# A change to a kernel

A Trainium2 kernel in Tile. Each change is traced through the code before it is run; then its result is given, and at the end why.

## The inputs

From the reference program:

~~~python
kernel_name = 'mk_seq_postln_d4_jaxref_r4_6b13e6'
~~~

The reference program's inputs, by name, type and shape:

~~~text
L0_attn_x: float32 [2, 1024, 1024]
L0_attn_Wqk_w: float32 [256, 1024]
L0_attn_Wqk_b: float32 [256]
L0_attn_Wv_w: float32 [128, 1024]
L0_attn_Wv_b: float32 [128]
L0_attn_Wo_w: float32 [1024, 128]
L0_attn_Wo_b: float32 [1024]
L0_ffn_up: float32 [16, 64, 256]
L0_ffn_down: float32 [16, 256, 64]
L0_ffn_perm: int32 [1024]
L1_attn_conv_w: float32 [3, 1024, 768]
L1_attn_conv_b: float32 [768]
L1_attn_wq: float32 [256, 16, 64]
L1_attn_bq: float32 [16, 64]
L1_attn_wk: float32 [256, 16, 64]
L1_attn_bk: float32 [16, 64]
L1_attn_wv: float32 [256, 16, 64]
L1_attn_bv: float32 [16, 64]
L1_attn_wo: float32 [16, 64, 256]
L1_attn_bo: float32 [256]
L1_attn_proj_w: float32 [256, 1024]
L1_attn_proj_b: float32 [1024]
L1_ffn_weight: float32 [1024, 1024]
L1_ffn_bias: float32 [1024]
L1_ffn_gate_w: float32 [8, 1024]
L1_ffn_in_channel_scale: float32 [8, 1024]
L1_ffn_out_channel_scale: float32 [8, 1024]
L2_attn_in_proj_w: float32 [1024, 4096]
L2_attn_conv_w: float32 [2048, 4]
L2_attn_conv_b: float32 [2048]
L2_attn_x_proj_w: float32 [96, 2048]
L2_attn_dt_proj_w: float32 [2048, 64]
L2_attn_dt_bias: float32 [2048]
L2_attn_A_log: float32 [2048, 16]
L2_attn_D_param: float32 [2048]
L2_attn_out_proj_w: float32 [1024, 2048]
L2_attn_dt_ln_w: float32 [64]
L2_attn_B_ln_w: float32 [16]
L2_attn_C_ln_w: float32 [16]
L2_ffn_w_packed: int32 [1024, 512]
L2_ffn_w_scales: float32 [1024, 8]
L2_ffn_perm: int32 [1024]
L2_ffn_bias: float32 [1024]
L3_attn_Wqkv: float32 [1024, 768]
L3_attn_bqkv: float32 [768]
L3_attn_Wo: float32 [256, 1024]
L3_attn_bo: float32 [1024]
L3_ffn_base_W: float32 [1024, 1024]
L3_ffn_base_b: float32 [1024]
L3_ffn_router_W: float32 [15, 1024]
L3_ffn_router_b: float32 [15]
L3_ffn_A: float32 [8, 16, 1024]
L3_ffn_B: float32 [8, 1024, 16]
L3_ffn_expert_map: int32 [15]
~~~

## The kernel

This version passes the check below. Parts that the changes do not touch are left out, as marked.

~~~python
import math
from contextlib import ExitStack
import concourse.bass as bass
import concourse.tile as tile
from concourse import mybir
from concourse.masks import make_identity
F = mybir.dt.float32
I = mybir.dt.int32
R = mybir.dt.float32r
AF = mybir.ActivationFunctionType
ALU = mybir.AluOpType
AX = mybir.AxisListType
PSUM = bass.MemoryType.PSUM
DRAM = bass.MemoryType.DRAM
P = 128
B = 2
S = 1024
D = 1024
NT = S // P
KD = D // P
HALF = 512
class Net:
    def __init__(self, ctx, tc, ins, out):
        self.tc, self.nc, self.i, self.out = tc, tc.nc, ins, out
        nc = self.nc
        self.const = ctx.enter_context(tc.tile_pool(name="const", bufs=1))
        self.wp = ctx.enter_context(tc.tile_pool(name="wp", bufs=10))
        self.bp = ctx.enter_context(tc.tile_pool(name="bp", bufs=2))
        self.sp = ctx.enter_context(tc.tile_pool(name="sp", bufs=3))
        self.pp = ctx.enter_context(tc.tile_pool(name="pp", bufs=8, space=PSUM))
        self.dp = ctx.enter_context(tc.tile_pool(name="dp", bufs=1, space=DRAM))
        self.count = 0
        self.evacs = 0
        c = self.const
        self.x = c.tile([P, NT, D], F, name="x")
        self.xT = c.tile([P, KD, S + 2], F, name="xT")
        nc.gpsimd.memset(self.xT[:, :, 0:1], 0.0)
        nc.gpsimd.memset(self.xT[:, :, S + 1 : S + 2], 0.0)
        self.ident = c.tile([P, P], F, name="ident")
        make_identity(nc, self.ident)
        self.eps5 = c.tile([P, 1], F, name="eps5")
        nc.gpsimd.memset(self.eps5, 1e-5)
        self.eps6 = c.tile([P, 1], F, name="eps6")
        nc.gpsimd.memset(self.eps6, 1e-6)
    def nm(self, s):
        self.count += 1
        return f"{s}_{self.count}"
    def ps(self):
        return self.pp.tile([P, HALF], F, tag="ps", name=self.nm("ps"))
    def small(self, shape, tag, dtype=F):
        return self.sp.tile(shape, dtype, tag=tag, name=self.nm(tag))
    def w(self, src=None, rows=P):
        t = self.wp.tile([P, 1024], F, tag="w", name=self.nm("w"))
        if src is not None:
            n = src.shape[-1]
            self.nc.sync.dma_start(t[:rows, :n], src)
        return t
    def param(self, pool, name, shape, dtype=F):
        t = pool.tile(shape, dtype, name=self.nm(name))
        self.nc.sync.dma_start(t, self.i[name])
        return t
    def row(self, name):
        t = self.bp.tile([P, D], F, tag="row", name=self.nm("row"))
        self.nc.sync.dma_start(t, self.i[name].partition_broadcast(P))
        return t
    def evac(self, out, in_):
        self.evacs += 1
        if self.evacs % 2:
            self.nc.vector.tensor_copy(out, in_)
        else:
            self.nc.scalar.copy(out, in_)
    def mm(self, out, pairs):
        n = len(pairs)
        for j, (lhsT, rhs) in enumerate(pairs):
            self.nc.tensor.matmul(out, lhsT, rhs, start=j == 0, stop=j == n - 1)
    def xcols(self, k, t0, n):
        return self.xT[:, k, 1 + t0 : 1 + t0 + n]
    def load_x(self, b):
        for tt in range(NT):
            self.nc.sync.dma_start(self.x[:, tt, :], self.i["x"][b, tt * P : (tt + 1) * P, :])
            self.to_xT(tt)
    def to_xT(self, tt):
        nc = self.nc
        for g in range(2):
            p = self.ps()
            for j in range(4):
                k = 4 * g + j
                nc.tensor.transpose(p[:, j * P : (j + 1) * P], self.x[:, tt, k * P : (k + 1) * P], self.ident)
            self.evac(
                self.xT[:, 4 * g : 4 * g + 4, 1 + tt * P : 1 + (tt + 1) * P],
                p.rearrange("p (k t) -> p k t", k=4),
            )
    def add_row(self, row):
        for tt in range(NT):
            self.nc.gpsimd.tensor_tensor(self.x[:, tt, :], self.x[:, tt, :], row, ALU.add)
    def add_x(self, tt, half, p):
        xs = self.x[:, tt, half * HALF : (half + 1) * HALF]
        self.nc.vector.tensor_tensor(xs, xs, p, ALU.add)
    def ln(self, tt):
        nc = self.nc
        st = self.small([P, 2, 6], "st")
        for h in range(2):
            nc.vector.bn_stats(st[:, h, :], self.x[:, tt, h * HALF : (h + 1) * HALF])
        mv = self.small([P, 2], "mv")
        nc.vector.bn_aggr(mv, st.rearrange("p a b -> p (a b)"))
        sd = self.small([P, 1], "sd")
        nc.scalar.activation(sd, mv[:, 1:2], AF.Sqrt, bias=self.eps5)
        rs = self.small([P, 1], "rs")
        nc.vector.reciprocal(rs, sd)
        nc.vector.tensor_scalar(self.x[:, tt, :], self.x[:, tt, :], mv[:, 0:1], rs, ALU.subtract, ALU.mult)
    def softmax_rows(self, t, shape, tag):
        nc = self.nc
        p, a, n = shape
        m = self.small([p, a], tag + "m")
        nc.vector.tensor_reduce(m, t, AX.X, ALU.max)
        nc.vector.tensor_tensor(t, t, m.unsqueeze(2).to_broadcast(shape), ALU.subtract)
        nc.scalar.activation(t, t, AF.Exp)
        s = self.small([p, a], tag + "s")
        nc.vector.tensor_reduce(s, t, AX.X, ALU.add)
        r = self.small([p, a], tag + "r")
        nc.vector.reciprocal(r, s)
        nc.vector.tensor_tensor(t, t, r.unsqueeze(2).to_broadcast(shape), ALU.mult)
    def l0_attn(self, b):
# ... lines 124 to 126 left out
        row = self.row("l0_bo")
        self.add_row(row)
        with self.tc.tile_pool(name=self.nm("l0a"), bufs=1) as lp, self.tc.tile_pool(name=self.nm("l0pt"), bufs=2) as ptp:
            bias = self.param(lp, "l0_bqkv", [P, 3])
            qT = lp.tile([P, 2, S], F, name=self.nm("qT"))
            kT = lp.tile([P, 2, S], F, name=self.nm("kT"))
            v = lp.tile([P, NT, 8, 32], F, name=self.nm("v"))
            ao = lp.tile([P, NT, P], F, name=self.nm("ao"))
# ... lines 135 to 138 left out
            nmax = [lp.tile([P, P], F, name=self.nm("nmax")) for _ in range(4)]
            for t in nmax:
                nc.gpsimd.memset(t, 0.0)
            for th in range(2):
                ts = slice(th * HALF, (th + 1) * HALF)
                for s, dst in ((0, qT), (1, kT), (2, v)):
# ... lines 145 to 148 left out
                    st = ptp.tile([P, HALF], F, tag="st", bufs=4, name=self.nm("st"))
# ... lines 150 to 161 left out
            for th in range(2):
# ... lines 163 to 186 left out
                for g in range(2):
                    po = self.ps()
                    for kt in range(NT):
# ... lines 190 to 199 left out
                        pt = ptp.tile([P, 4, HALF], F, tag="pt", bufs=3, name=self.nm("pt"))
# ... lines 201 to 210 left out
                    oT = ptp.tile([P, HALF], F, tag="oT", name=self.nm("oT"))
# ... lines 212 to 218 left out
                    on = ptp.tile([P, 16, 16], F, tag="on", name=self.nm("on"))
# ... lines 220 to 231 left out
                for tt in range(4 * th, 4 * th + 4):
                    p = self.ps()
                    nc.tensor.transpose(p[:, :P], ao[:, tt, :], self.ident)
                    aoT = ptp.tile([P, P], F, tag="aoT", name=self.nm("aoT"))
# ... lines 236 to 242 left out
    def l0_ffn(self, b):
# ... lines 244 to 246 left out
        xd = self.dp.tile([D, S], F, name=self.nm("xd"))
        yd = self.dp.tile([D, S], F, name=self.nm("yd"))
        with self.tc.tile_pool(name=self.nm("l0f"), bufs=1) as lp, self.tc.tile_pool(name=self.nm("l0g"), bufs=2) as gp:
# ... lines 250 to 252 left out
            for j in range(KD):
                t = lp.tile([P, S], F, tag="t", bufs=9, name=self.nm("t"))
# ... lines 255 to 257 left out
                o = gp.tile([P, S], F, tag="o", name=self.nm("o"))
                for th in range(2):
                    po = self.ps()
                    gl = gp.tile([P, 2, 2, HALF], F, tag="g", bufs=3, name=self.nm("g"))
# ... lines 262 to 292 left out
            for k in range(KD):
                t = lp.tile([P, S], F, tag="t", bufs=9, name=self.nm("t"))
# ... lines 295 to 306 left out
    def l1_attn(self, b):
        nc, i = self.nc, self.i
        row = self.row("l1_projb")
        self.add_row(row)
        with self.tc.tile_pool(name=self.nm("l1a"), bufs=1) as lp, self.tc.tile_pool(name=self.nm("l1s"), bufs=2) as spool:
# ... lines 312 to 315 left out
            mask = lp.tile([P, P], F, name=self.nm("mask"))
# ... lines 317 to 321 left out
            qkv = lp.tile([P, 6, S], F, name=self.nm("qkv"))
# ... lines 323 to 337 left out
            for th in range(2):
                ts = slice(th * HALF, (th + 1) * HALF)
                qh = lp.tile([P, 8, HALF], F, tag="qh", name=self.nm("qh"))
                kh = lp.tile([P, 8, HALF], F, tag="kh", name=self.nm("kh"))
                vh = lp.tile([P, 4, D], F, tag="vh", name=self.nm("vh"))
# ... lines 343 to 387 left out
                o2 = spool.tile([P, 2, HALF], F, tag="o2", bufs=1, name=self.nm("o2"))
# ... lines 389 to 412 left out
    def l1_softmax(self, p, mask, spool):
        nc = self.nc
        s = spool.tile([P, 4, P], F, tag="s", bufs=4, name=self.nm("s"))
# ... lines 416 to 418 left out
        nm = self.small([P, 4], "l1m")
        nc.vector.tensor_reduce(nm, s, AX.X, ALU.max, negate=True)
# ... lines 421 to 431 left out
        pt = spool.tile([P, HALF], F, tag="pt", bufs=4, name=self.nm("pt"))
        nc.vector.tensor_copy(pt, p)
        return pt
    def l1_ffn(self, b):
        nc, i = self.nc, self.i
        row = self.row("l1_fb")
        self.add_row(row)
        with self.tc.tile_pool(name=self.nm("l1f"), bufs=1) as lp, self.tc.tile_pool(name=self.nm("l1t"), bufs=2) as tp:
# ... lines 440 to 442 left out
            ws = lp.tile([P, KD, D], R, name=self.nm("ws"))
# ... lines 444 to 449 left out
            rt = lp.tile([P, NT, 8], F, name=self.nm("rt"))
            nc.vector.tensor_copy(rt, p[:, :64].rearrange("p (t e) -> p t e", e=8))
            self.softmax_rows(rt, [P, NT, 8], "l1f")
            rT = lp.tile([8, S], F, name=self.nm("rT"))
# ... lines 454 to 458 left out
            for th in range(2):
                hi = lp.tile([P, KD, HALF], R, tag="hi", name=self.nm("hi"))
                lo = lp.tile([P, KD, HALF], R, tag="lo", name=self.nm("lo"))
                for k in range(KD):
                    p = self.ps()
                    nc.tensor.matmul(
                        p, ics[:, k * P : (k + 1) * P], rT[:, th * HALF : (th + 1) * HALF], start=True, stop=True
                    )
                    xs = self.xcols(k, th * HALF, HALF)
                    nc.vector.tensor_tensor(xs, xs, p, ALU.mult)
                    nc.scalar.copy(hi[:, k, :], xs)
                    nc.vector.tensor_tensor(lo[:, k, :], xs, hi[:, k, :].bitcast(F), ALU.subtract)
                for q in range(4):
                    tt = 4 * th + q
                    for nh in range(2):
                        ns = slice(nh * HALF, (nh + 1) * HALF)
                        p = self.ps()
                        nc.tensor.matmul(p, rT[:, tt * P : (tt + 1) * P], ocs[:, ns], start=True, stop=True)
                        os = tp.tile([P, HALF], F, tag="os", name=self.nm("os"))
                        nc.scalar.copy(os, p)
                        p = self.ps()
                        self.mm(
                            p, [(t[:, k, q * P : (q + 1) * P], ws[:, k, ns]) for k in range(KD) for t in (hi, lo)]
                        )
                        nc.vector.tensor_tensor(os, os, p, ALU.mult)
                        self.add_x(tt, nh, os)
                    self.ln(tt)
                    self.to_xT(tt)
    def l2_attn(self, b):
        nc, i = self.nc, self.i
        NCH, N, R, T = 16, 16, 64, 256
        bcd = self.dp.tile([2 * N, S], F, name=self.nm("bcd"))
        with (
            self.tc.tile_pool(name=self.nm("l2a"), bufs=1) as lp,
            self.tc.tile_pool(name=self.nm("l2bc"), bufs=9) as bcp,
            self.tc.tile_pool(name=self.nm("l2t"), bufs=2) as tp,
        ):
            cw = self.param(lp, "l2_convw", [P, NCH, 4])
            cb = self.param(lp, "l2_convb", [P, NCH])
            dtb = self.param(lp, "l2_dtb", [P, NCH])
            dpar = self.param(lp, "l2_D", [P, NCH])
            A = self.param(lp, "l2_Alog", [P, NCH, N])
            nc.scalar.activation(A, A, AF.Exp)
            nc.vector.tensor_scalar(A, A, -1.0, None, ALU.mult)
            lnw = lp.tile([P, R + 2 * N], F, name=self.nm("lnw"))
            nc.sync.dma_start(lnw, i["l2_lnw"].partition_broadcast(P))
            hist = lp.tile([P, NCH, 3], F, name=self.nm("hist"))
            nc.gpsimd.memset(hist, 0.0)
            hst = lp.tile([P, NCH, N], F, name=self.nm("hst"))
            nc.gpsimd.memset(hst, 0.0)
            for u in range(2):
                u0 = u * HALF
                xc = lp.tile([P, NCH, HALF], F, tag="xc", name=self.nm("xc"))
                for c in range(NCH):
                    w = self.w(i["l2_in"][c])
                    p = self.ps()
                    self.mm(p, [(w[:, k * P : (k + 1) * P], self.xcols(k, u0, HALF)) for k in range(KD)])
                    xp = tp.tile([P, HALF + 3], F, tag="xp", name=self.nm("xp"))
                    nc.gpsimd.tensor_copy(xp[:, 0:3], hist[:, c, :])
                    nc.scalar.copy(xp[:, 3:], p)
                    nc.gpsimd.tensor_copy(hist[:, c, :], xp[:, HALF:])
                    acc = xc[:, c, :]
                    nc.vector.tensor_scalar(
                        acc, xp[:, 0:HALF], cw[:, c, 0:1], cb[:, c : c + 1], ALU.mult, ALU.add
                    )
                    for k in range(1, 4):
                        nc.vector.scalar_tensor_tensor(
                            acc, xp[:, k : k + HALF], cw[:, c, k : k + 1], acc, ALU.mult, ALU.add
                        )
                    nc.scalar.activation(acc, acc, AF.Silu)
                wx = [self.w(i["l2_xp"][j]) for j in range(2)]
                pT = self.ps()
                NF = R + 2 * N
                for tt in range(4):
                    p = self.ps()
                    self.mm(
                        p[:, :NF],
                        [
                            (xc[:, c, tt * P : (tt + 1) * P], wx[c // 8][:, (c % 8) * NF : (c % 8 + 1) * NF])
                            for c in range(NCH)
                        ],
                    )
                    pn = tp.tile([P, NF], F, tag="pn", name=self.nm("pn"))
                    nc.scalar.activation(pn, p[:, :NF], AF.Square)
                    ss = self.small([P, 3], "ss")
                    for j, (lo, n) in enumerate(((0, R), (R, N), (R + N, N))):
                        nc.vector.tensor_reduce(ss[:, j : j + 1], pn[:, lo : lo + n], AX.X, ALU.add)
                    nc.scalar.activation(ss[:, 0:1], ss[:, 0:1], AF.Sqrt, bias=self.eps6, scale=1.0 / R)
                    last = nc.scalar.activation(ss[:, 1:3], ss[:, 1:3], AF.Sqrt, bias=self.eps6, scale=1.0 / N)
                    rr = self.small([P, 3], "rr")
                    nc.vector.reciprocal(rr, ss)
                    for j, (lo, n) in enumerate(((0, R), (R, N), (R + N, N))):
                        nc.vector.scalar_tensor_tensor(
                            pn[:, lo : lo + n], p[:, lo : lo + n], rr[:, j : j + 1], lnw[:, lo : lo + n], ALU.mult, ALU.mult
                        )
                    nc.tensor.transpose(pT[:NF, tt * P : (tt + 1) * P], pn, self.ident)
                dbc = lp.tile([NF, HALF], F, tag="dbc", name=self.nm("dbc"))
                nc.vector.tensor_copy(dbc, pT[:NF, :])
                nc.gpsimd.dma_start(bcd[:, u0 : u0 + HALF], dbc[R:NF, :])
                wd = [self.w(i["l2_dtw"][j], R) for j in range(2)]
                with self.tc.issue_after(last.ins):
                    table = nc.scalar.preload_act_table_set("natural_log_exp_and_others")
                for s in range(2):
                    l0 = s * T
                    t0 = u0 + l0
                    bc = []
                    for j in range(8):
                        t = bcp.tile([P, 4, T], F, tag="bc", name=self.nm("bc"))
                        nc.gpsimd.dma_start(t, bcd[4 * j : 4 * j + 4, t0 : t0 + T].partition_broadcast(P))
                        bc.append(t)
                    for c in range(NCH):
                        self.l2_chunk(
                            c, t0, xc[:, c, l0 : l0 + T], dbc[0:R, l0 : l0 + T], wd, bc, hst, A, dtb, dpar, tp, table
                        )
                for nh in range(2):
                    acc = [self.ps() for _ in range(4)]
                    for c2 in range(NCH // 2):
                        w = self.w(i["l2_out"][nh, c2])
                        for cc in range(2):
                            c = 2 * c2 + cc
                            for tt in range(4):
                                nc.tensor.matmul(
                                    acc[tt],
                                    xc[:, c, tt * P : (tt + 1) * P],
                                    w[:, cc * HALF : (cc + 1) * HALF],
                                    start=c == 0,
                                    stop=c == NCH - 1,
                                )
                    for tt in range(4):
                        self.add_x(4 * u + tt, nh, acc[tt])
                for tt in range(4):
                    self.ln(4 * u + tt)
                    self.to_xT(4 * u + tt)
    def l2_chunk(self, c, t0, xc, dtr, wd, bc, hst, A, dtb, dpar, tp, table):
        nc, i = self.nc, self.i
        T, R = 256, 64
        def tmp(tag, bufs=1):
            return tp.tile([P, T], F, tag=tag, bufs=bufs, name=self.nm(tag))
        p = self.ps()
        nc.tensor.matmul(p[:, :T], wd[c // 8][:R, (c % 8) * P : (c % 8 + 1) * P], dtr, start=True, stop=True)
        e = tmp("e")
        with self.tc.issue_after(table.ins):
            nc.scalar.activation(e, p[:, :T], AF.Abs, bias=dtb[:, c : c + 1])
        nc.scalar.activation(e, e, AF.Exp, scale=-1.0)
        dt = tmp("dt", 2)
        nc.vector.tensor_scalar(dt, p[:, :T], dtb[:, c : c + 1], 0.0, ALU.add, ALU.max)
        one = tmp("one")
        nc.gpsimd.tensor_scalar(one, e, 1.0, None, ALU.add)
        lg = tmp("lg")
        nc.scalar.activation(lg, one, AF.Ln)
        nc.gpsimd.tensor_scalar(one, one, 1.0, None, ALU.subtract)
        nc.gpsimd.tensor_tensor(e, e, one, ALU.subtract)
        nc.gpsimd.tensor_tensor(lg, lg, e, ALU.add)
        nc.vector.tensor_tensor(dt, dt, lg, ALU.add)
        dtx = tmp("dtx", 2)
        nc.vector.tensor_tensor(dtx, dt, xc, ALU.mult)
        w = self.w(i["l2_in"][16 + c])
        pz = self.ps()
        self.mm(pz[:, :T], [(w[:, k * P : (k + 1) * P], self.xcols(k, t0, T)) for k in range(KD)])
        sz = tmp("sz")
        nc.scalar.activation(sz, pz[:, :T], AF.Exp, scale=-1.0)
        nc.vector.tensor_scalar(sz, sz, 3e38, 1.0, ALU.min, ALU.add)
        nc.vector.reciprocal(sz, sz)
        nc.vector.tensor_tensor(sz, sz, pz[:, :T], ALU.mult)
        py = self.ps()
        for j in range(4):
            dA = self.w().rearrange("p (n t) -> p n t", n=4)
            h = self.w().rearrange("p (n t) -> p n t", n=4)
            for n in range(4):
                nc.scalar.activation(dA[:, n, :], dt, AF.Exp, scale=A[:, c, 4 * j + n : 4 * j + n + 1])
            nc.vector.tensor_tensor(h, bc[j], dtx.unsqueeze(1).to_broadcast([P, 4, T]), ALU.mult)
            for n in range(4):
                nc.vector.tensor_tensor_scan(
                    h[:, n, :], dA[:, n, :], h[:, n, :], hst[:, c, 4 * j + n : 4 * j + n + 1], ALU.mult, ALU.add
                )
            nc.gpsimd.tensor_copy(hst[:, c, 4 * j : 4 * j + 4], h[:, :, T - 1])
            nc.vector.tensor_tensor(dA, h, bc[4 + j], ALU.mult)
            for n in range(4):
                nc.tensor.matmul(
                    py[:, :T], self.ident, dA[:, n, :], start=j == 0 and n == 0, stop=j == 3 and n == 3
                )
        nc.vector.scalar_tensor_tensor(xc, xc, dpar[:, c : c + 1], py[:, :T], ALU.mult, ALU.add)
        nc.vector.tensor_tensor(xc, xc, sz, ALU.mult)
    def l2_dequant(self):
        nc, i = self.nc, self.i
        self.wq = self.dp.tile([D, D], F, name="wq")
        with self.tc.tile_pool(name="deq", bufs=1) as lp:
            idx = self.param(lp, "l2_perm", [P, 4, 2], I)
            for c in range(4):
                sc = self.w()
                for g in range(2):
                    nc.sync.dma_start(
                        sc[64 * g : 64 * g + 64, :], i["l2_scales"][2 * c + g].partition_broadcast(64)
                    )
                pk = lp.tile([P, D], I, tag="pk", name=self.nm("pk"))
                nc.sync.dma_start(pk, i["l2_packed"][c * P : (c + 1) * P, :])
                for s in range(2):
                    q = lp.tile([P, D], I, tag="q", name=self.nm("q"))
                    if s == 0:
                        nc.vector.tensor_scalar(q, pk, 15, None, ALU.bitwise_and)
                    else:
                        nc.vector.tensor_scalar(q, pk, 4, 15, ALU.logical_shift_right, ALU.bitwise_and)
                    f = self.w()
                    nc.vector.scalar_tensor_tensor(f, q, 8.0, sc, ALU.subtract, ALU.mult)
                    nc.gpsimd.indirect_dma_start(
                        out=self.wq[:],
                        out_offset=bass.IndirectOffsetOnAxis(ap=idx[:, c, s : s + 1], axis=0),
                        in_=f,
                        in_offset=None,
                    )
    def l2_ffn(self, b):
        row = self.row("l2_fb")
        self.add_row(row)
        wt = [self.w(self.wq[k * P : (k + 1) * P, :]) for k in range(KD)]
        for tt in range(NT):
            for nh in range(2):
                p = self.ps()
                self.mm(p, [(self.xcols(k, tt * P, P), wt[k][:, nh * HALF : (nh + 1) * HALF]) for k in range(KD)])
                self.add_x(tt, nh, p)
            self.ln(tt)
            self.to_xT(tt)
    def l3_attn(self, b):
        nc, i = self.nc, self.i
        row = self.row("l3_bo")
        self.add_row(row)
        wt = [self.w(i["l3_wqkv"][k]) for k in range(KD)]
        with self.tc.tile_pool(name=self.nm("l3a"), bufs=1) as lp, self.tc.tile_pool(name=self.nm("l3p"), bufs=2) as tp:
            bqk = self.param(lp, "l3_bqk", [P, 4])
            bv = lp.tile([P, 256], F, name=self.nm("bv"))
            nc.sync.dma_start(bv, i["l3_bv"].partition_broadcast(P))
            qk = lp.tile([P, 4, S], F, name=self.nm("qk"))
            v = lp.tile([P, NT, 256], F, name=self.nm("v"))
# ... lines 691 to 704 left out
            for th in range(2):
                pt = lp.tile([P, NT, HALF], F, tag="pt", bufs=2, name=self.nm("pt"))
                rinv = lp.tile([P, 4], F, tag="rinv", bufs=2, name=self.nm("rinv"))
                for q in range(4):
# ... lines 709 to 722 left out
                    pr = tp.tile([P, S], F, tag="pr", name=self.nm("pr"))
# ... lines 724 to 738 left out
                oT = tp.tile([P, 2, HALF], F, tag="oT", bufs=1, name=self.nm("oT"))
# ... lines 740 to 755 left out
    def l3_ffn(self, b):
        nc, i = self.nc, self.i
        NR = 15
        row = self.row("l3_fb")
        self.add_row(row)
        with self.tc.tile_pool(name=self.nm("l3f"), bufs=1) as lp:
            rw = self.param(lp, "l3_rw", [P, KD, NR])
            rb = lp.tile([P, NR], F, name=self.nm("rb"))
            nc.sync.dma_start(rb, i["l3_rb"].partition_broadcast(P))
            mp = self.param(lp, "l3_map", [NR, 1], I)
            mf = lp.tile([NR, 1], F, name=self.nm("mf"))
            nc.vector.tensor_copy(mf, mp)
            ei = lp.tile([NR, 8, 16], I, name=self.nm("ei"))
            nc.gpsimd.iota(ei, pattern=[[1, 8], [0, 16]], base=0, channel_multiplier=0)
            oh = lp.tile([NR, P], F, name=self.nm("oh"))
            nc.vector.tensor_copy(oh, ei.rearrange("p a b -> p (a b)"))
            nc.vector.tensor_scalar(oh, oh, mf, None, ALU.is_equal)
            before = lp.tile([P, NR, NR], F, name=self.nm("before"))
# ... lines 774 to 781 left out
            pr = lp.tile([P, NT, NR], F, name=self.nm("pr"))
# ... lines 783 to 792 left out
            gt = lp.tile(sh, F, name=self.nm("gt"))
            eq = lp.tile(sh, F, name=self.nm("eq"))
            for tt in range(NT):
                nc.vector.tensor_tensor(gt[:, tt], other[:, tt], own[:, tt], ALU.is_gt)
                nc.vector.tensor_tensor(eq[:, tt], other[:, tt], own[:, tt], ALU.is_equal)
                nc.vector.tensor_tensor(eq[:, tt], eq[:, tt], before, ALU.mult)
                nc.vector.tensor_tensor(gt[:, tt], gt[:, tt], eq[:, tt], ALU.add)
            rank = lp.tile([P, NT, NR], F, name=self.nm("rank"))
            nc.vector.tensor_reduce(rank, gt, AX.X, ALU.add)
            nc.vector.scalar_tensor_tensor(pr, rank, 7.5, pr, ALU.is_lt, ALU.mult)
            prT = lp.tile([NR, S], F, name=self.nm("prT"))
            for th in range(2):
                p = self.ps()
                for j in range(4):
                    nc.tensor.transpose(p[:NR, j * P : (j + 1) * P], pr[:, 4 * th + j, :], self.ident)
                nc.vector.tensor_copy(prT[:, th * HALF : (th + 1) * HALF], p[:NR, :])
            wa = self.w(i["l3_A"])
            hT = lp.tile([P, S], F, name=self.nm("hT"))
            for th in range(2):
                ts = slice(th * HALF, (th + 1) * HALF)
                p = self.ps()
                self.mm(p, [(wa[:, k * P : (k + 1) * P], self.xcols(k, th * HALF, HALF)) for k in range(KD)])
                nc.scalar.mul(hT[:, ts], p, 2.0)
                p = self.ps()
                nc.tensor.matmul(p, oh, prT[:, ts], start=True, stop=True)
                nc.vector.tensor_tensor(hT[:, ts], hT[:, ts], p, ALU.mult)
            wt = [self.w(i["l3_fw"][k]) for k in range(KD)]
            wb = self.w(i["l3_B"])
            for tt in range(NT):
                for nh in range(2):
                    ns = slice(nh * HALF, (nh + 1) * HALF)
                    p = self.ps()
                    self.mm(
                        p,
                        [(self.xcols(k, tt * P, P), wt[k][:, ns]) for k in range(KD)]
                        + [(hT[:, tt * P : (tt + 1) * P], wb[:, ns])],
                    )
                    self.add_x(tt, nh, p)
                self.ln(tt)
                nc.sync.dma_start(self.out[b, tt * P : (tt + 1) * P, :], self.x[:, tt, :])
def net_kernel(tc, ins, out):
    with ExitStack() as ctx:
        net = Net(ctx, tc, ins, out)
        for b in range(B):
            net.load_x(b)
# ... lines 838 to 845 left out
def layouts(g):
    import numpy as np
    c = np.ascontiguousarray
    def rows(w, per):
        k, n = w.shape
        return c(w.reshape(k // (per * P), per, P, n).transpose(0, 2, 1, 3).reshape(-1, P, per * n))
    def cols(v):
        return c(v.reshape(-1, P).T)
    o = {"x": c(g("L0_attn_x"))}
    w = g("L0_attn_Wqk_w").reshape(P, 2, D)
    bias = g("L0_attn_Wqk_b").reshape(P, 2)
# ... lines 857 to 863 left out
    o["l0_perm"] = cols(g("L0_ffn_perm"))
    cw = g("L1_attn_conv_w").reshape(3, KD, P, 6, P)
    o["l1_conv"] = c(cw.transpose(3, 0, 2, 1, 4).reshape(6, 3, P, 1024))
    o["l1_convb"] = cols(g("L1_attn_conv_b"))
    for n in "qkv":
        o[f"l1_w{n}"] = rows(g(f"L1_attn_w{n}").reshape(256, 1024), 1)
    o["l1_bq"] = cols(g("L1_attn_bq").reshape(-1))
    o["l1_bk"] = cols(g("L1_attn_bk").reshape(-1))
    o["l1_bv"] = c(g("L1_attn_bv").reshape(-1))
    o["l1_wo"] = rows(g("L1_attn_wo").reshape(1024, 256), 4)
    o["l1_bo"] = cols(g("L1_attn_bo"))
    o["l1_proj"] = rows(g("L1_attn_proj_w"), 1)
    o["l1_projb"] = c(g("L1_attn_proj_b"))
    o["l1_fw"] = rows(g("L1_ffn_weight").T, 1)
    o["l1_fb"] = c(g("L1_ffn_bias"))
    o["l1_gate"] = rows(g("L1_ffn_gate_w").T, 8)[0].reshape(P, KD, 8)
    o["l1_ics"] = c(g("L1_ffn_in_channel_scale"))
    o["l1_ocs"] = c(g("L1_ffn_out_channel_scale"))
    w = g("L2_attn_in_proj_w").reshape(KD, P, 32, P)
    o["l2_in"] = c(w.transpose(2, 1, 0, 3).reshape(32, P, 1024))
    o["l2_convw"] = c(g("L2_attn_conv_w").reshape(16, P, 4).transpose(1, 0, 2))
    o["l2_convb"] = cols(g("L2_attn_conv_b"))
    o["l2_xp"] = rows(g("L2_attn_x_proj_w").T, 8)
    o["l2_dtw"] = c(g("L2_attn_dt_proj_w").T.reshape(64, 2, 1024).transpose(1, 0, 2))
    o["l2_dtb"] = cols(g("L2_attn_dt_bias"))
    o["l2_Alog"] = c(g("L2_attn_A_log").reshape(16, P, 16).transpose(1, 0, 2))
    o["l2_D"] = cols(g("L2_attn_D_param"))
    w = g("L2_attn_out_proj_w").T.reshape(8, 2, P, 2, HALF)
    o["l2_out"] = c(w.transpose(3, 0, 2, 1, 4).reshape(2, 8, P, 1024))
    o["l2_lnw"] = np.concatenate([g("L2_attn_dt_ln_w"), g("L2_attn_B_ln_w"), g("L2_attn_C_ln_w")])
    o["l2_packed"] = c(g("L2_ffn_w_packed").T)
    o["l2_scales"] = c(g("L2_ffn_w_scales").T)
    o["l2_perm"] = c(g("L2_ffn_perm").reshape(4, P, 2).transpose(1, 0, 2))
    o["l2_fb"] = c(g("L2_ffn_bias"))
    o["l3_wqkv"] = rows(g("L3_attn_Wqkv"), 1)
    o["l3_bqk"] = cols(g("L3_attn_bqkv")[:512])
    o["l3_bv"] = c(g("L3_attn_bqkv")[512:])
    o["l3_wo"] = rows(g("L3_attn_Wo"), 1)
    o["l3_bo"] = c(g("L3_attn_bo"))
    o["l3_fw"] = rows(g("L3_ffn_base_W").T, 1)
    o["l3_fb"] = c(g("L3_ffn_base_b"))
    o["l3_rw"] = rows(g("L3_ffn_router_W").T, 8)[0].reshape(P, KD, 15)
    o["l3_rb"] = c(g("L3_ffn_router_b"))
    o["l3_A"] = rows(g("L3_ffn_A").reshape(P, D).T, 8)[0]
    o["l3_B"] = c(g("L3_ffn_B").transpose(0, 2, 1).reshape(P, 1024))
    o["l3_map"] = c(g("L3_ffn_expert_map").reshape(15, 1))
    return o
def kernel(**inputs):
    import numpy as np
    import concourse.bacc as bacc
    from concourse.bass_utils import run_bass_kernel_spmd
    arrays = layouts(lambda name: np.asarray(inputs[name]))
    nc = bacc.Bacc("TRN2", target_bir_lowering=False, num_devices=1)
    ins = {
        name: nc.dram_tensor(name, a.shape, mybir.dt.from_np(a.dtype), kind="ExternalInput").ap()
        for name, a in arrays.items()
    }
    out = nc.dram_tensor("out", (B, S, D), F, kind="ExternalOutput").ap()
# ... lines 922 to 926 left out
~~~

## The check

Each version is built for the chip and then run in the instruction-level simulator with its race detector on. The run must end, and the outputs must be finite and agree with the reference within bounds. A version can fail by a data race, a semaphore race, a deadlock, NaN or inf, wrong values, a read of memory that it has not written, or a refusal by the build. The simulator fills memory that was never written with NaN and refuses most reads of bytes that still belong to an earlier tile. Tile gives a tile its slot at its first write; tiles of one tag take their slots in the order in which the code first writes them, while other ready work may be reordered; a deadlock over slots is found when the kernel is built.

## Change 1, to the kernel above

~~~diff
--- before.py
+++ after.py
@@ -19,12 +19,13 @@
 NT = S // P
 KD = D // P
 HALF = 512
+WB = 8
 class Net:
     def __init__(self, ctx, tc, ins, out):
         self.tc, self.nc, self.i, self.out = tc, tc.nc, ins, out
         nc = self.nc
         self.const = ctx.enter_context(tc.tile_pool(name="const", bufs=1))
-        self.wp = ctx.enter_context(tc.tile_pool(name="wp", bufs=10))
+        self.wp = ctx.enter_context(tc.tile_pool(name="wp", bufs=WB))
         self.bp = ctx.enter_context(tc.tile_pool(name="bp", bufs=2))
         self.sp = ctx.enter_context(tc.tile_pool(name="sp", bufs=3))
         self.pp = ctx.enter_context(tc.tile_pool(name="pp", bufs=8, space=PSUM))
@@ -42,6 +43,10 @@
         nc.gpsimd.memset(self.eps5, 1e-5)
         self.eps6 = c.tile([P, 1], F, name="eps6")
         nc.gpsimd.memset(self.eps6, 1e-6)
+        self.one = c.tile([P, 1], F, name="one")
+        nc.gpsimd.memset(self.one, 1.0)
+        self.sel = c.tile([P, 4, 32], F, name="sel")
+        nc.sync.dma_start(self.sel, self.i["l2_sel"])
     def nm(self, s):
         self.count += 1
         return f"{s}_{self.count}"
@@ -486,100 +491,164 @@
                     self.to_xT(tt)
     def l2_attn(self, b):
         nc, i = self.nc, self.i
-        NCH, N, R, T = 16, 16, 64, 256
-        bcd = self.dp.tile([2 * N, S], F, name=self.nm("bcd"))
+        NCH, N, NR = 16, 16, 64
+        NF = NR + 2 * N
         with (
             self.tc.tile_pool(name=self.nm("l2a"), bufs=1) as lp,
-            self.tc.tile_pool(name=self.nm("l2bc"), bufs=9) as bcp,
+            self.tc.tile_pool(name=self.nm("l2q"), bufs=3) as qp,
             self.tc.tile_pool(name=self.nm("l2t"), bufs=2) as tp,
         ):
             cw = self.param(lp, "l2_convw", [P, NCH, 4])
             cb = self.param(lp, "l2_convb", [P, NCH])
             dtb = self.param(lp, "l2_dtb", [P, NCH])
             dpar = self.param(lp, "l2_D", [P, NCH])
-            A = self.param(lp, "l2_Alog", [P, NCH, N])
+            A = self.param(lp, "l2_Alog", [P, NCH * N])
             nc.scalar.activation(A, A, AF.Exp)
             nc.vector.tensor_scalar(A, A, -1.0, None, ALU.mult)
-            lnw = lp.tile([P, R + 2 * N], F, name=self.nm("lnw"))
+            lnw = lp.tile([P, NF], F, name=self.nm("lnw"))
             nc.sync.dma_start(lnw, i["l2_lnw"].partition_broadcast(P))
+            wx = lp.tile([P, NCH * NF], F, name=self.nm("wx"))
+            for j in range(2):
+                nc.sync.dma_start(wx[:, j * 8 * NF : (j + 1) * 8 * NF], i["l2_xp"][j])
+            wd = [self.w(i["l2_dtw"][j], NR) for j in range(2)]
             hist = lp.tile([P, NCH, 3], F, name=self.nm("hist"))
             nc.gpsimd.memset(hist, 0.0)
-            hst = lp.tile([P, NCH, N], F, name=self.nm("hst"))
-            nc.gpsimd.memset(hst, 0.0)
-            for u in range(2):
+            hst = lp.tile([P, NCH * N], F, name=self.nm("hst"))
+            def tmp(tag, bufs=2, n=HALF):
+                return tp.tile([P, n], F, tag=tag, bufs=bufs, name=self.nm(tag))
+            def dram(tag, n=HALF):
+                return [self.dp.tile([P, n], F, name=self.nm(tag)) for _ in range(NCH)]
+            xcd, szd, ddd, yd = [[dram(t, n) for _ in range(2)] for t, n in
+                                 (("xcd", HALF), ("szd", HALF), ("ddd", 2 * HALF), ("yd", HALF))]
+            px = {}
+            def l2_in(u, c):
                 u0 = u * HALF
-                xc = lp.tile([P, NCH, HALF], F, tag="xc", name=self.nm("xc"))
-                for c in range(NCH):
-                    w = self.w(i["l2_in"][c])
-                    p = self.ps()
-                    self.mm(p, [(w[:, k * P : (k + 1) * P], self.xcols(k, u0, HALF)) for k in range(KD)])
-                    xp = tp.tile([P, HALF + 3], F, tag="xp", name=self.nm("xp"))
-                    nc.gpsimd.tensor_copy(xp[:, 0:3], hist[:, c, :])
-                    nc.scalar.copy(xp[:, 3:], p)
-                    nc.gpsimd.tensor_copy(hist[:, c, :], xp[:, HALF:])
-                    acc = xc[:, c, :]
-                    nc.vector.tensor_scalar(
-                        acc, xp[:, 0:HALF], cw[:, c, 0:1], cb[:, c : c + 1], ALU.mult, ALU.add
-                    )
-                    for k in range(1, 4):
+                w = self.w(i["l2_in"][c])
+                p = self.ps()
+                self.mm(p, [(w[:, k * P : (k + 1) * P], self.xcols(k, u0, HALF)) for k in range(KD)])
+                xp = tmp("xp", n=HALF + 3)
+                nc.gpsimd.tensor_copy(xp[:, 0:3], hist[:, c, :])
+                nc.scalar.copy(xp[:, 3:], p)
+                nc.gpsimd.tensor_copy(hist[:, c, :], xp[:, HALF:])
+                w = self.w(i["l2_in"][16 + c])
+                p = self.ps()
+                self.mm(p, [(w[:, k * P : (k + 1) * P], self.xcols(k, u0, HALF)) for k in range(KD)])
+                acc = tmp("xo")
+                nc.scalar.activation(acc, xp[:, 0:HALF], AF.Identity, scale=cw[:, c, 0:1], bias=cb[:, c : c + 1])
+                for k in range(1, 4):
+                    nc.vector.scalar_tensor_tensor(
+                        acc, xp[:, k : k + HALF], cw[:, c, k : k + 1], acc, ALU.mult, ALU.add
+                    )
+                nc.scalar.activation(acc, acc, AF.Silu)
+                nc.sync.dma_start(xcd[u][c][:], acc)
+                sz = tmp("zo")
+                nc.scalar.activation(sz, p, AF.Silu)
+                nc.sync.dma_start(szd[u][c][:], sz)
+                if c == 0:
+                    px[u] = self.ps()
+                nc.tensor.matmul(
+                    px[u][:NF, :], wx[:, c * NF : (c + 1) * NF], acc, start=c == 0, stop=c == NCH - 1
+                )
+            def l2_norm(u):
+                raw = tmp("xo")
+                nc.scalar.copy(raw[:NF, :], px[u][:NF, :])
+                p = self.ps()
+                for tt in range(4):
+                    nc.tensor.transpose(
+                        p[:, tt * NF : (tt + 1) * NF], raw[:NF, tt * P : (tt + 1) * P], self.ident[:NF, :NF]
+                    )
+                pT = self.ps()
+                pn = tmp("pn", 1, 4 * NF)
+                nc.scalar.activation(pn, p[:, : 4 * NF], AF.Square)
+                ss = self.small([P, 4, 3], "ss")
+                parts = ((0, NR), (NR, N), (NR + N, N))
+                pnv, pv = [t.rearrange("p (t f) -> p t f", f=NF) for t in (pn, p[:, : 4 * NF])]
+                for j, (lo, n) in enumerate(parts):
+                    nc.vector.tensor_reduce(ss[:, :, j], pnv[:, :, lo : lo + n], AX.X, ALU.add)
+                nc.scalar.activation(ss[:, :, 0:1], ss[:, :, 0:1], AF.Sqrt, bias=self.eps6, scale=1.0 / NR)
+                nc.scalar.activation(ss[:, :, 1:3], ss[:, :, 1:3], AF.Sqrt, bias=self.eps6, scale=1.0 / N)
+                rr = self.small([P, 4, 3], "rr")
+                nc.vector.reciprocal(rr, ss)
+                for tt in range(4):
+                    for j, (lo, n) in enumerate(parts):
                         nc.vector.scalar_tensor_tensor(
-                            acc, xp[:, k : k + HALF], cw[:, c, k : k + 1], acc, ALU.mult, ALU.add
+                            pnv[:, tt, lo : lo + n], pv[:, tt, lo : lo + n], rr[:, tt, j : j + 1],
+                            lnw[:, lo : lo + n], ALU.mult, ALU.mult,
                         )
-                    nc.scalar.activation(acc, acc, AF.Silu)
-                wx = [self.w(i["l2_xp"][j]) for j in range(2)]
-                pT = self.ps()
-                NF = R + 2 * N
-                for tt in range(4):
-                    p = self.ps()
-                    self.mm(
-                        p[:, :NF],
-                        [
-                            (xc[:, c, tt * P : (tt + 1) * P], wx[c // 8][:, (c % 8) * NF : (c % 8 + 1) * NF])
-                            for c in range(NCH)
-                        ],
-                    )
-                    pn = tp.tile([P, NF], F, tag="pn", name=self.nm("pn"))
-                    nc.scalar.activation(pn, p[:, :NF], AF.Square)
-                    ss = self.small([P, 3], "ss")
-                    for j, (lo, n) in enumerate(((0, R), (R, N), (R + N, N))):
-                        nc.vector.tensor_reduce(ss[:, j : j + 1], pn[:, lo : lo + n], AX.X, ALU.add)
-                    nc.scalar.activation(ss[:, 0:1], ss[:, 0:1], AF.Sqrt, bias=self.eps6, scale=1.0 / R)
-                    last = nc.scalar.activation(ss[:, 1:3], ss[:, 1:3], AF.Sqrt, bias=self.eps6, scale=1.0 / N)
-                    rr = self.small([P, 3], "rr")
-                    nc.vector.reciprocal(rr, ss)
-                    for j, (lo, n) in enumerate(((0, R), (R, N), (R + N, N))):
-                        nc.vector.scalar_tensor_tensor(
-                            pn[:, lo : lo + n], p[:, lo : lo + n], rr[:, j : j + 1], lnw[:, lo : lo + n], ALU.mult, ALU.mult
+                    nc.tensor.transpose(pT[:NF, tt * P : (tt + 1) * P], pnv[:, tt, :], self.ident)
+                dbc = tp.tile([NF, HALF], F, tag="dbc", bufs=1, name=self.nm("dbc"))
+                nc.vector.tensor_copy(dbc, pT[:NF, :])
+                bcd = self.dp.tile([2 * N, HALF], F, name=self.nm("bcd"))
+                nc.sync.dma_start(bcd[:], dbc[NR:NF, :])
+                br, cr = tmp("br", 1), tmp("cr", 1)
+                for t, r0 in ((br, 0), (cr, N)):
+                    nc.sync.dma_start(t, bcd[r0 : r0 + N, :].unsqueeze(0).to_broadcast([8, N, HALF]))
+                return dbc, br, cr
+            def l2_dt(u, c, dbc):
+                p = self.ps()
+                nc.tensor.matmul(
+                    p, wd[c // 8][:NR, (c % 8) * P : (c % 8 + 1) * P], dbc[0:NR, :], start=True, stop=True
+                )
+                xc = tmp("xi")
+                nc.sync.dma_start(xc, xcd[u][c][:])
+                e, one, lg = tmp("e", 1), tmp("one", 1), tmp("lg", 1)
+                dd = tmp("dd", n=2 * HALF)
+                dt, dtx = dd[:, 0:HALF], dd[:, HALF:]
+                nc.scalar.activation(e, p, AF.Abs, bias=dtb[:, c : c + 1])
+                nc.scalar.activation(e, e, AF.Exp, scale=-1.0)
+                nc.vector.tensor_scalar(dt, p, dtb[:, c : c + 1], 0.0, ALU.add, ALU.max)
+                nc.scalar.activation(one, e, AF.Identity, bias=self.one)
+                nc.scalar.activation(lg, one, AF.Ln)
+                nc.vector.scalar_tensor_tensor(e, one, 1.0, e, ALU.subtract, ALU.subtract)
+                nc.gpsimd.tensor_tensor(lg, lg, e, ALU.subtract)
+                nc.gpsimd.tensor_tensor(dt, dt, lg, ALU.add)
+                nc.gpsimd.tensor_tensor(dtx, dt, xc, ALU.mult)
+                nc.sync.dma_start(ddd[u][c][:], dd)
+            def l2_scan(u, c, br, cr):
+                xc, sz = tmp("xs"), tmp("zs")
+                nc.sync.dma_start(xc, xcd[u][c][:])
+                nc.sync.dma_start(sz, szd[u][c][:])
+                py = self.ps()
+                rows = ddd[u][c].rearrange("(j q d) t -> q d j t", j=4, q=4)
+                for q in range(4):
+                    dt = qp.tile([P, 4, HALF], F, tag="dt", bufs=2, name=self.nm("dt"))
+                    h = qp.tile([P, 4, HALF], F, tag="h", name=self.nm("h"))
+                    for t, t0 in ((dt, 0), (h, HALF)):
+                        for j in range(4):
+                            nc.sync.dma_start(
+                                t[:, j], rows[q][:, j, t0 : t0 + HALF].unsqueeze(1).to_broadcast([8, N, HALF])
+                            )
+                    nc.gpsimd.tensor_tensor(h, h, br.unsqueeze(1).to_broadcast([P, 4, HALF]), ALU.mult)
+                    g0 = c * 16 + 4 * q
+                    for j in range(4):
+                        dA = self.ps()
+                        nc.scalar.activation(dA, dt[:, j, :], AF.Exp, scale=A[:, g0 + j : g0 + j + 1])
+                        nc.vector.tensor_tensor_scan(
+                            h[:, j, :], dA, h[:, j, :], hst[:, g0 + j : g0 + j + 1] if u else 0.0, ALU.mult, ALU.add
                         )
-                    nc.tensor.transpose(pT[:NF, tt * P : (tt + 1) * P], pn, self.ident)
-                dbc = lp.tile([NF, HALF], F, tag="dbc", name=self.nm("dbc"))
-                nc.vector.tensor_copy(dbc, pT[:NF, :])
-                nc.gpsimd.dma_start(bcd[:, u0 : u0 + HALF], dbc[R:NF, :])
-                wd = [self.w(i["l2_dtw"][j], R) for j in range(2)]
-                with self.tc.issue_after(last.ins):
-                    table = nc.scalar.preload_act_table_set("natural_log_exp_and_others")
-                for s in range(2):
-                    l0 = s * T
-                    t0 = u0 + l0
-                    bc = []
-                    for j in range(8):
-                        t = bcp.tile([P, 4, T], F, tag="bc", name=self.nm("bc"))
-                        nc.gpsimd.dma_start(t, bcd[4 * j : 4 * j + 4, t0 : t0 + T].partition_broadcast(P))
-                        bc.append(t)
-                    for c in range(NCH):
-                        self.l2_chunk(
-                            c, t0, xc[:, c, l0 : l0 + T], dbc[0:R, l0 : l0 + T], wd, bc, hst, A, dtb, dpar, tp, table
-                        )
+                    if u == 0:
+                        nc.scalar.copy(hst[:, g0 : g0 + 4], h[:, :, HALF - 1])
+                    nc.vector.tensor_tensor(h, h, cr.unsqueeze(1).to_broadcast([P, 4, HALF]), ALU.mult)
+                    for j in range(4):
+                        r = slice(32 * j, 32 * j + 32)
+                        nc.tensor.matmul(py[r, :], self.sel[:, q, :], h[:, j, :], start=q == 0, stop=q == 3)
+                nc.vector.scalar_tensor_tensor(xc, xc, dpar[:, c : c + 1], py, ALU.mult, ALU.add)
+                nc.vector.tensor_tensor(xc, xc, sz, ALU.mult)
+                nc.sync.dma_start(yd[u][c][:], xc)
+            def l2_out(u):
                 for nh in range(2):
                     acc = [self.ps() for _ in range(4)]
                     for c2 in range(NCH // 2):
                         w = self.w(i["l2_out"][nh, c2])
+                        y = self.w()
+                        for cc in range(2):
+                            nc.sync.dma_start(y[:, cc * HALF : (cc + 1) * HALF], yd[u][2 * c2 + cc][:])
                         for cc in range(2):
                             c = 2 * c2 + cc
                             for tt in range(4):
                                 nc.tensor.matmul(
                                     acc[tt],
-                                    xc[:, c, tt * P : (tt + 1) * P],
+                                    y[:, cc * HALF + tt * P : cc * HALF + (tt + 1) * P],
                                     w[:, cc * HALF : (cc + 1) * HALF],
                                     start=c == 0,
                                     stop=c == NCH - 1,
@@ -589,56 +658,21 @@
                 for tt in range(4):
                     self.ln(4 * u + tt)
                     self.to_xT(4 * u + tt)
-    def l2_chunk(self, c, t0, xc, dtr, wd, bc, hst, A, dtb, dpar, tp, table):
-        nc, i = self.nc, self.i
-        T, R = 256, 64
-        def tmp(tag, bufs=1):
-            return tp.tile([P, T], F, tag=tag, bufs=bufs, name=self.nm(tag))
-        p = self.ps()
-        nc.tensor.matmul(p[:, :T], wd[c // 8][:R, (c % 8) * P : (c % 8 + 1) * P], dtr, start=True, stop=True)
-        e = tmp("e")
-        with self.tc.issue_after(table.ins):
-            nc.scalar.activation(e, p[:, :T], AF.Abs, bias=dtb[:, c : c + 1])
-        nc.scalar.activation(e, e, AF.Exp, scale=-1.0)
-        dt = tmp("dt", 2)
-        nc.vector.tensor_scalar(dt, p[:, :T], dtb[:, c : c + 1], 0.0, ALU.add, ALU.max)
-        one = tmp("one")
-        nc.gpsimd.tensor_scalar(one, e, 1.0, None, ALU.add)
-        lg = tmp("lg")
-        nc.scalar.activation(lg, one, AF.Ln)
-        nc.gpsimd.tensor_scalar(one, one, 1.0, None, ALU.subtract)
-        nc.gpsimd.tensor_tensor(e, e, one, ALU.subtract)
-        nc.gpsimd.tensor_tensor(lg, lg, e, ALU.add)
-        nc.vector.tensor_tensor(dt, dt, lg, ALU.add)
-        dtx = tmp("dtx", 2)
-        nc.vector.tensor_tensor(dtx, dt, xc, ALU.mult)
-        w = self.w(i["l2_in"][16 + c])
-        pz = self.ps()
-        self.mm(pz[:, :T], [(w[:, k * P : (k + 1) * P], self.xcols(k, t0, T)) for k in range(KD)])
-        sz = tmp("sz")
-        nc.scalar.activation(sz, pz[:, :T], AF.Exp, scale=-1.0)
-        nc.vector.tensor_scalar(sz, sz, 3e38, 1.0, ALU.min, ALU.add)
-        nc.vector.reciprocal(sz, sz)
-        nc.vector.tensor_tensor(sz, sz, pz[:, :T], ALU.mult)
-        py = self.ps()
-        for j in range(4):
-            dA = self.w().rearrange("p (n t) -> p n t", n=4)
-            h = self.w().rearrange("p (n t) -> p n t", n=4)
-            for n in range(4):
-                nc.scalar.activation(dA[:, n, :], dt, AF.Exp, scale=A[:, c, 4 * j + n : 4 * j + n + 1])
-            nc.vector.tensor_tensor(h, bc[j], dtx.unsqueeze(1).to_broadcast([P, 4, T]), ALU.mult)
-            for n in range(4):
-                nc.vector.tensor_tensor_scan(
-                    h[:, n, :], dA[:, n, :], h[:, n, :], hst[:, c, 4 * j + n : 4 * j + n + 1], ALU.mult, ALU.add
-                )
-            nc.gpsimd.tensor_copy(hst[:, c, 4 * j : 4 * j + 4], h[:, :, T - 1])
-            nc.vector.tensor_tensor(dA, h, bc[4 + j], ALU.mult)
-            for n in range(4):
-                nc.tensor.matmul(
-                    py[:, :T], self.ident, dA[:, n, :], start=j == 0 and n == 0, stop=j == 3 and n == 3
-                )
-        nc.vector.scalar_tensor_tensor(xc, xc, dpar[:, c : c + 1], py[:, :T], ALU.mult, ALU.add)
-        nc.vector.tensor_tensor(xc, xc, sz, ALU.mult)
+            for c in range(NCH):
+                l2_in(0, c)
+            nbc = l2_norm(0)
+            for u in range(2):
+                dbc, br, cr = nbc
+                l2_dt(u, 0, dbc)
+                for c in range(NCH):
+                    if c < NCH - 1:
+                        l2_dt(u, c + 1, dbc)
+                    l2_scan(u, c, br, cr)
+                    if u == 0:
+                        l2_in(1, c)
+                if u == 0:
+                    nbc = l2_norm(1)
+                l2_out(u)
     def l2_dequant(self):
         nc, i = self.nc, self.i
         self.wq = self.dp.tile([D, D], F, name="wq")
@@ -817,7 +851,7 @@
                 nc.tensor.matmul(p, oh, prT[:, ts], start=True, stop=True)
                 nc.vector.tensor_tensor(hT[:, ts], hT[:, ts], p, ALU.mult)
             wt = [self.w(i["l3_fw"][k]) for k in range(KD)]
-            wb = self.w(i["l3_B"])
+            wb = self.param(lp, "l3_B", [P, D])
             for tt in range(NT):
                 for nh in range(2):
                     ns = slice(nh * HALF, (nh + 1) * HALF)
@@ -886,7 +920,9 @@
     o["l2_xp"] = rows(g("L2_attn_x_proj_w").T, 8)
     o["l2_dtw"] = c(g("L2_attn_dt_proj_w").T.reshape(64, 2, 1024).transpose(1, 0, 2))
     o["l2_dtb"] = cols(g("L2_attn_dt_bias"))
-    o["l2_Alog"] = c(g("L2_attn_A_log").reshape(16, P, 16).transpose(1, 0, 2))
+    o["l2_Alog"] = c(g("L2_attn_A_log").reshape(16, 4, 4, 8, 16).transpose(3, 4, 0, 2, 1).reshape(P, 256))
+    eye = np.eye(32, dtype=np.float32).reshape(4, 8, 32)
+    o["l2_sel"] = c(np.repeat(eye.transpose(1, 0, 2)[:, None], 16, 1).reshape(P, 4, 32))
     o["l2_D"] = cols(g("L2_attn_D_param"))
     w = g("L2_attn_out_proj_w").T.reshape(8, 2, P, 2, HALF)
     o["l2_out"] = c(w.transpose(3, 0, 2, 1, 4).reshape(2, 8, P, 1024))
~~~

### Trace

1. The diff, in order.
 - `WB = 8`: pool `wp` shrinks from 10 to 8 slots of 4 KiB.
 - `self.one` [P,1] and `self.sel` [P,4,32] are added to `const`; `sel` is loaded from `l2_sel`.
 - `l2_attn` is rewritten as helpers: `l2_in`, `l2_norm`, `l2_dt`, `l2_scan`, `l2_out`. Pools `l2q` and `l2t` replace `l2bc`; DRAM tiles `xcd, szd, ddd, yd, bcd` appear; the PSUM tag stays `ps` with 8 banks.
 - `l2_chunk` and its `issue_after` edges go.
 - `l3_B` moves from a `w` slot to `lp`.
 - `l2_Alog` gets a new layout and `l2_sel` is new.

2. `wp` with 8 slots: which printed code holds most? `l2_ffn` holds `wt`, 8 tiles, nothing else. `l3_ffn` writes `wa`, uses it for `hT`, then writes 8 `wt`; the eighth needs `wa` free, and `wa`'s matmuls come earlier in the code. The ninth holder, `wb`, is now `self.param(lp, "l3_B", [P, D])`, and `o["l3_B"]` is (P,1024). `l2_attn` holds 2 `wd` throughout, leaving 6 for `l2_in` (one at a time, twice) and `l2_out` (`w`, `y`). No cycle there. The `w` uses in `l0_*`, `l1_*` and most of `l3_attn` are left out, so nothing is claimed for them.

3. SBUF bytes per partition in `l2_attn`.
 - Base: `x` 32768, `xT` 8·1026·4 = 32832, `ident` 512, `sel` 512, `wp` 32768, `bp` 8192: 107584.
 - `lp`: `wx` 6144, `A` and `hst` 2048, the rest about 1 KiB: about 9200.
 - `qp`: `dt` 2·8192 and `h` 3·8192: 40960.
 - `tp`: `xp` 4160, six double pieces `xo zo xi xs zs` at 4096 and `dd` at 8192, then `pn` 1536, `dbc br cr e one lg` 6·2048. Correction: five tags at 4096 plus `dd` 8192 give 28672; with the others 46656.
 - Sum about 204400. The small `sp` tiles add about 1.5 KB where printed. Against about 208 KiB some 7 KB remain. The old form sums to about 203650 likewise, so growth is under 1 KiB. It fits.

4. PSUM slots. `l2_in(1, c)` runs inside the u = 0 loop, so `px[1]` lives from c = 0 to `l2_norm(1)`. Beside it live `py`, rotating `dA`, and short `p` tiles: is there a cycle? `py` is first written by the q = 0 matmuls, after `dA` for j = 0..3, each of which frees after its scan. `l2_norm` needs `px`, `p`, `pT`. `l2_out(0)` takes four `acc` after `nbc = l2_norm(1)` has copied `px[1]` into `raw`. At no point do eight banks wait on a later tile.

5. Accumulation in `py`. `nc.tensor.matmul(py[r, :], self.sel[:, q, :], h[:, j, :], start=q == 0, stop=q == 3)` opens four groups in one bank, on rows 0–31, 32–63, 64–95, 96–127. Does `start` for j = 1 wipe j = 0? The Trainium skill's PSUM page confines the clear to the bank times the 32-partition quadrants written, and calls groups in different quadrants independent. Each group starts in its own quadrant at q = 0 and adds for q = 1..3. The TensorE page admits output starts at 0/32/64/96. The contraction is 128 rows for all four, so no differing row tiles share the bank.

6. Channel mapping. `"(j q d) t -> q d j t"` means channel 32j+8q+d. `rows[q][:, j, ...]` is [8,512], repeated 16 times, so partition p = 16d+n. `br` is rows 0–15 of `bcd` repeated 8 times, also p = 16d+n. Alog (c,j,q,d,n) transposed `(3, 4, 0, 2, 1)` gives rows d·16+n and column 16c+4q+j; the code uses `g0 = c * 16 + 4 * q` plus j. `sel[16d+n, q, m]` is 1 at m = 8q+d, so output row 32j+8q+d. For q = 2, d = 5, j = 3: channel 117 in, row 96+21 = 117 out. They agree.

7. Scan state. For u = 0 the initial value is 0.0 and `nc.scalar.copy(hst[:, g0 : g0 + 4], h[:, :, HALF - 1])` stores all 256 columns over 16 c and 4 q. For u = 1 each is read. Is h overwritten by the `cr` product first? The copy precedes it in the code on the same tile, and Tile orders that read before the write. The missing memset leaves nothing unwritten.

8. DRAM hand-offs. `xcd[0][c]` is written in `l2_in(0,c)` before any `l2_dt`; `xcd[1][c]` during u = 0, read at u = 1. `ddd[u][c+1]` is written one scan ahead. `yd[u]` is complete before `l2_out(u)`. Could 16 tiles built in one comprehension share a `bufs=1` slot? Names are unique through `self.nm`, and `nmax` keeps four live tiles that way. The tiles come from a Tile pool, so accesses are tracked and waits are on completion.

9. Late `xT` writes. `l2_out(0)` calls `to_xT(0..3)`, columns 1–512. `l2_in(1,c)` reads columns 513–1024 and comes earlier in the code. `hist` carries the last three of u = 0: `xp[:, HALF:]`. Channel c of u = 1 follows all of `l2_in(0, ·)`.

10. `l2_norm`. `px` rows 0–95 are copied to `raw`, transposed four times into 4·96 = 384 columns, within a bank. `ss[:, :, j]` and `pnv[:, :, lo:lo+n]` give [P,4]. `pv` is the only PSUM input of each product. `dbc`, `br`, `cr` with one buffer are rewritten only by `l2_norm(1)`, after `l2_scan(0,15)` in the code, so the wait is on earlier work.

11. Arithmetic of `l2_dt`. e becomes (one−1)−e and lg subtracts it: ln(1+e)+e−(one−1), the former correction. `Silu` on z replaces z/(1+exp(−z)). GpSimd sees only SBUF tiles. `dA` in PSUM is fp32, written by ScalarE, and is the scan's only PSUM input.

12. Broadcast DMAs. The destination `t[:, j]` is [128,512] while the source is [8,16,512]: a refusal? Element counts match at 65536 and the SBUF side steps partitions in dim 0 only, so the mis-addressing rule for later dims does not apply. The Trainium skill even describes a leading zero-stride broadcast, only as slower. Whether the builder demands equal shapes is not shown.

13. Weighing: the printed lines show no fault. Residual risks are left-out `w` users under 8 slots and the unequal DMA shapes. The riskiest new access is the quadrant-wise accumulation in `py`, closed by `r = slice(32 * j, 32 * j + 32)` with `start=q == 0`. The forecast is a pass.

Verdict before the run: it passes the check (chance of passing: 70 in 100).

### Result

The version passed the check. It also gave the right result on a Trainium2 chip.

## Why change 1 passed

A near version deadlocked:

~~~text
DeadlockException: Deadlock detected!
Tile row_3814_15410 (needed by I-15411, InstDMACopy from kernel.py::69) is waiting for a slot of tag 'row' of pool 'bp' (bufs=2); all of that tag's slots are held by row_3167_13235, row_3806_15381.
Tile w_3098_12856 (needed by I-12857, InstDMACopy from kernel.py::61) is waiting for a slot of tag 'w' of pool 'wp' (bufs=8); all of that tag's slots are held by w_3090_12840, w_3091_12842, w_3092_12844, w_3093_12846, w_3094_12848, w_3095_12850, w_3096_12852, w_3097_12854.
[cut]
~~~

From that version to this one:

~~~diff
--- before.py
+++ after.py
@@ -852,5 +852,5 @@
                 nc.vector.tensor_tensor(hT[:, ts], hT[:, ts], p, ALU.mult)
             wt = [self.w(i["l3_fw"][k]) for k in range(KD)]
-            wb = self.w(i["l3_B"])
+            wb = self.param(lp, "l3_B", [P, D])
             for tt in range(NT):
                 for nh in range(2):
~~~

Tile refuses a build in which a tile waits for a slot whose holders cannot be released before that tile is used. This rule comes from the check's text and the message.

The place most easily broken was `l3_ffn` once `WB = 8` set `wp` to eight slots. `wt` fills all eight. Each output group runs eight products with `wt[k]` plus `(hT[...], wb[:, ns])`, and every later `tt` reads the same `wt`. So `wb` is needed in the first group while no `wt` tile is free until the last.

The near version had `wb = self.w(i["l3_B"])`, a ninth `w` tile. Its message fits: `w_3098_12856` waits, and `w_3090_12840` to `w_3097_12854` hold all slots. Nine consecutive names match `wt` followed directly by `wb`. The wait for `row_3814_15410` is likely a knock-on.

The passing line, `wb = self.param(lp, "l3_B", [P, D])`, takes the slot from `lp`, so `w` needs only the eight `wt` there, after `wa` is released. In the kernel before the change the same `self.w` line was safe because `bufs=10` left room for nine. The near version gave no program, so nothing reached a chip.

The trace in hindsight. Step 2 decided it: it counted eight `wt`, saw `wa` released by earlier matmuls, and named `wb` as "The ninth holder" that moved to `lp`. The near run confirms that count.

Step 3 is false where it says "growth is under 1 KiB" and "about 203650". Counted the same way, the old form is 115264 + 37888 + 36864 + 13120 = 203136, and the new one about 204400, so growth is about 1.25 KiB. The new total and the fit stand. Step 1 is also false where it counts `l2t` among the replacing pools and `bcd` among the tiles that appear: both stood in the old `l2_attn`; only `l2q` replaces `l2bc`, and `bcd` is now made in `l2_norm` with half the columns. Nothing later rests on that.

The pass settles step 12's doubt about unequal DMA shapes and step 2's doubt about `w` users in left-out lines, neither of which the printed code closed.

To carry over. When a change cuts a pool's `bufs`, count at every use of that tag the tiles that one accumulation group needs together and later groups still read, including any single tile loaded after a list that fills the pool.
